# A change to a kernel

A Trainium2 kernel in Tile. Each change is traced through the code before it is run; then its result is given, and at the end why.

## The inputs

From the reference program:

~~~python
kernel_name = 'mk_decoder_postln_d2_seqx_r8_086ed8'
~~~

The reference program's inputs, by name, type and shape:

~~~text
x: float32 [32, 56, 128]
ctx_1024: float32 [32, 1500, 128]
L0_attn_wq: float32 [128, 128]
L0_attn_bq: float32 [128]
L0_attn_wk: float32 [128, 128]
L0_attn_bk: float32 [128]
L0_attn_wv: float32 [128, 128]
L0_attn_bv: float32 [128]
L0_attn_wo: float32 [128, 128]
L0_attn_bo: float32 [128]
L0_xattn_Wk: float32 [128, 128]
L0_xattn_Wv: float32 [128, 128]
L0_xattn_bv: float32 [128]
L0_xattn_Wq: float32 [128, 128]
L0_xattn_bq: float32 [128]
L0_xattn_Wo: float32 [128, 128]
L0_xattn_bo: float32 [128]
L0_ffn_w_up: float32 [8, 512, 128]
L0_ffn_w_down: float32 [8, 128, 512]
L0_ffn_b_up: float32 [8, 512]
L0_ffn_b_down: float32 [8, 128]
L0_ffn_w_router: float32 [8, 128]
L1_attn_ln_g: float32 [128]
L1_attn_ln_b: float32 [128]
L1_attn_mix_w: float32 [128, 1, 3]
L1_attn_mix_b: float32 [128]
L1_attn_Wi: float32 [128, 128]
L1_attn_bi: float32 [128]
L1_attn_Wsin: float32 [128, 32]
L1_attn_bsin: float32 [32]
L1_attn_Wd: float32 [128, 32]
L1_attn_bd: float32 [32]
L1_attn_Wsel: float32 [128, 32]
L1_attn_bsel: float32 [32]
L1_attn_Wso: float32 [32, 128]
L1_attn_bso: float32 [128]
L1_attn_Wg: float32 [128, 128]
L1_attn_bg: float32 [128]
L1_attn_Wout: float32 [128, 128]
L1_attn_bout: float32 [128]
L1_xattn_ln_gamma: float32 [128]
L1_xattn_ln_beta: float32 [128]
L1_xattn_w_q: float32 [128, 1024]
L1_xattn_w_kv: float32 [128, 2048]
L1_xattn_w_out: float32 [1024, 128]
L1_xattn_b_out: float32 [128]
L1_xattn_gate: float32 [1]
L1_ffn_shared_gate: float32 [256, 128]
L1_ffn_shared_up: float32 [256, 128]
L1_ffn_shared_down: float32 [128, 256]
L1_ffn_gate_w: float32 [8, 128, 256]
L1_ffn_up_w: float32 [8, 128, 256]
L1_ffn_down_w: float32 [8, 256, 128]
L1_ffn_router_w: float32 [8, 128]
L1_ffn_routing_bias: float32 [8]
~~~

## The kernel

This version passes the check below.

~~~python
import math
from contextlib import ExitStack
import concourse.bass as bass
import concourse.tile as tile
from concourse import mybir
from concourse.masks import make_identity
from concourse._compat import with_exitstack
F32 = mybir.dt.float32
AF = mybir.ActivationFunctionType
ALU = mybir.AluOpType
AX = mybir.AxisListType
B, S, D, SK = 32, 56, 128, 1500
G = 4
NG = B // G
T = G * S
NJ = G // 2
TP = 2 * S
H0, DH0, WIN = 16, 8, 32
H1, DH1 = 16, 64
E = 8
U0, U1 = 512, 256
SD = 32
PK, CK = 125, 12
NS, CS = 3, 4
EPS = 1e-5
NEG = -1.0e30
SQ = [
    "wq0", "wk0", "wv0", "wo0", "xq0", "xk0", "xv0", "xo0", "wi1", "wg1", "wout1",
]
C_SIN = len(SQ) * D
C_DEC = C_SIN + SD
C_SEL = C_DEC + SD
C_R0 = C_SEL + SD
C_R1 = C_R0 + E
N_SQ = C_R1 + E
VEC = [
    "bq0", "bk0", "bv0", "xbq0", "xbv0", "lng1", "lnb1", "mixb1", "mw0", "mw1", "mw2",
    "bi1", "bg1", "bso1", "xg1", "xb1",
]
C_BUP = len(VEC)
N_VEC = C_BUP + E * U0 // D
SVEC = ["bsin1", "bdec1", "bsel1"]
ROW = ["bo0", "xbo0", "bout1", "xbo1"]
C_RB = len(ROW) * D
C_GATE = C_RB + E
N_ROW = C_GATE + 1
@with_exitstack
def decoder_kernel(
    ctx: ExitStack,
    tc: tile.TileContext,
    x: bass.AP,
    mem: bass.AP,
    sq_w: bass.AP,
    vecs: bass.AP,
    svecs: bass.AP,
    rows: bass.AP,
    wup0: bass.AP,
    wdn0: bass.AP,
    bdn0: bass.AP,
    wso1: bass.AP,
    heads1: bass.AP,
    shared1: bass.AP,
    gate1: bass.AP,
    up1: bass.AP,
    down1: bass.AP,
    out: bass.AP,
):
    nc = tc.nc
    PSUM = bass.MemoryType.PSUM
    P = 128
    const = ctx.enter_context(tc.tile_pool(name="const", bufs=1))
    p_sc = ctx.enter_context(tc.tile_pool(name="p_sc", bufs=4, space=PSUM))
    p_tr = ctx.enter_context(tc.tile_pool(name="p_tr", bufs=2, space=PSUM))
    p_mm = ctx.enter_context(tc.tile_pool(name="p_mm", bufs=2, space=PSUM))
    def bank(pool, tag):
        return pool.tile([P, 512], F32, tag=tag, name=tag)
    ident = const.tile([P, P], F32, name="ident")
    make_identity(nc, ident)
    vec = const.tile([P, N_VEC], F32, name="vec")
    nc.sync.dma_start(vec, vecs)
    sq = const.tile([P, N_SQ], F32, name="sq")
    for lo, hi in ((0, 4 * D), (4 * D, 8 * D), (8 * D, N_SQ)):
        nc.sync.dma_start(sq[:, lo:hi], sq_w[:, lo:hi])
    row = const.tile([P, N_ROW], F32, name="row")
    nc.sync.dma_start(row, rows.to_broadcast([P, N_ROW]))
    svec = const.tile([SD, len(SVEC)], F32, name="svec")
    nc.sync.dma_start(svec, svecs)
    wso = const.tile([SD, D], F32, name="wso")
    nc.sync.dma_start(wso, wso1)
    bdn = const.tile([E, D], F32, name="bdn")
    nc.sync.dma_start(bdn, bdn0)
    wup = const.tile([P, E * U0], F32, name="wup")
    wdn = const.tile([P, E * U0], F32, name="wdn")
    w_sh = const.tile([P, 3 * U1], F32, name="w_sh")
    w_g1 = const.tile([P, E * U1], F32, name="w_g1")
    w_u1 = const.tile([P, E * U1], F32, name="w_u1")
    w_d1 = const.tile([P, E * U1], F32, name="w_d1")
    m1 = const.tile([P, H1, D], F32, name="m1")
    n1 = const.tile([P, H1, D], F32, name="n1")
    def sqw(name):
        i = SQ.index(name)
        return sq[:, i * D : (i + 1) * D]
    def vcol(name):
        i = VEC.index(name)
        return vec[:, i : i + 1]
    def rowb(name):
        i = ROW.index(name)
        return row[:TP, i * D : (i + 1) * D]
    hmask = const.tile([P, H0], F32, name="hmask")
    nc.gpsimd.memset(hmask, 1.0)
    nc.gpsimd.affine_select(
        out=hmask, in_=hmask, compare_op=ALU.is_ge, fill=0.0, base=0,
        pattern=[[-DH0, H0]], channel_multiplier=1,
    )
    nc.gpsimd.affine_select(
        out=hmask, in_=hmask, compare_op=ALU.is_ge, fill=0.0, base=DH0 - 1,
        pattern=[[DH0, H0]], channel_multiplier=-1,
    )
    wmask = const.tile([TP, TP], F32, name="wmask")
    nc.gpsimd.memset(wmask, 0.0)
    for base, step, mult in ((WIN, -1, 1), (WIN, 1, -1)):
        nc.gpsimd.affine_select(
            out=wmask, in_=wmask, compare_op=ALU.is_ge, fill=NEG, base=base,
            pattern=[[step, TP]], channel_multiplier=mult,
        )
    nc.gpsimd.affine_select(
        out=wmask[:, :S], in_=wmask[:, :S], compare_op=ALU.is_ge, fill=NEG,
        base=S - 1, pattern=[[0, S]], channel_multiplier=-1,
    )
    nc.gpsimd.affine_select(
        out=wmask[:, S:], in_=wmask[:, S:], compare_op=ALU.is_ge, fill=NEG,
        base=-S, pattern=[[0, S]], channel_multiplier=1,
    )
    eid = const.tile([TP, NJ, E], F32, name="eid")
    nc.gpsimd.iota(
        eid, pattern=[[0, NJ], [1, E]], base=0, channel_multiplier=0,
        allow_small_or_imprecise_dtypes=True,
    )
    eid_far = const.tile([TP, NJ, E], F32, name="eid_far")
    nc.gpsimd.tensor_scalar(eid_far, eid, float(E), None, ALU.add)
    mhalf = const.tile([P, 1], F32, name="mhalf")
    nc.gpsimd.memset(mhalf, -0.5)
    tgate = const.tile([P, 1], F32, name="tgate")
    nc.scalar.activation(tgate, row[:, C_GATE : C_GATE + 1], AF.Tanh)
    gbias = const.tile([TP, D], F32, name="gbias")
    nc.gpsimd.tensor_scalar(gbias, rowb("xbo1"), tgate[:TP], None, ALU.mult)
    with tc.tile_pool(name="setup", bufs=1) as setup:
        hw = setup.tile([P, 4, H1 // 2, D], F32, name="hw")
        nc.gpsimd.dma_start(hw, heads1)
        nc.gpsimd.dma_start(wup, wup0)
        nc.gpsimd.dma_start(wdn, wdn0)
        for dst, a, b, sc in ((m1, 0, 1, DH1**-0.5), (n1, 2, 3, 1.0)):
            for q in range(2):
                for par in range(2):
                    ps = bank(p_mm, "mm")
                    r0 = par * DH1
                    for i in range(4):
                        nc.tensor.matmul(
                            ps[:, i * D : (i + 1) * D],
                            lhsT=hw[r0 : r0 + DH1, a, 4 * q + i, :],
                            rhs=hw[r0 : r0 + DH1, b, 4 * q + i, :],
                            start=True, stop=True,
                        )
                    nc.vector.tensor_scalar_mul(
                        dst[:, 8 * q + par : 8 * q + 8 : 2, :],
                        ps.rearrange("p (h d) -> p h d", h=4), sc,
                    )
    nc.gpsimd.dma_start(w_sh, shared1)
    nc.gpsimd.dma_start(w_g1, gate1)
    nc.gpsimd.dma_start(w_u1, up1)
    nc.gpsimd.dma_start(w_d1, down1)
    mempool = ctx.enter_context(tc.tile_pool(name="mem", bufs=G))
    big = ctx.enter_context(tc.tile_pool(name="big", bufs=4))
    wide = ctx.enter_context(tc.tile_pool(name="wide", bufs=7))
    tok = ctx.enter_context(tc.tile_pool(name="tok", bufs=8))
    hid = ctx.enter_context(tc.tile_pool(name="hid", bufs=2))
    one = ctx.enter_context(tc.tile_pool(name="one", bufs=1))
    two = ctx.enter_context(tc.tile_pool(name="two", bufs=2))
    tiny = ctx.enter_context(tc.tile_pool(name="tiny", bufs=4))
    def big_tile():
        return big.tile([P, H0 * TP], F32, tag="big", name="big")
    def wide_tile():
        return wide.tile([P, T], F32, tag="wide", name="wide")
    def tok_tile():
        return tok.tile([TP, D], F32, tag="tok", name="tok")
    def pair(t, j):
        return t[:, j * TP : (j + 1) * TP]
    def linear(lhsT, rhs, n, m=P, pool=p_mm, tag="mm"):
        ps = bank(pool, tag)
        nc.tensor.matmul(ps[:m, :n], lhsT=lhsT, rhs=rhs, start=True, stop=True)
        return ps[:m, :n]
    def affine(out, in_, bias, scale=1.0):
        nc.scalar.activation(out, in_, AF.Identity, bias=bias, scale=scale)
    def transposed(tiles):
        ps = bank(p_tr, "tr")
        for j, t in enumerate(tiles):
            nc.tensor.transpose(pair(ps, j), t, ident[:TP, :TP])
        return ps[:, :T]
    def to_features(tiles):
        t = wide_tile()
        nc.any.tensor_copy(t, transposed(tiles))
        return t
    def normalize(r):
        st = tiny.tile([TP, 6], F32, tag="st", name="st")
        nc.vector.bn_stats(st, r)
        mv = tiny.tile([TP, 2], F32, tag="mv", name="mv")
        nc.vector.bn_aggr(mv, st)
        rs = tiny.tile([TP, 1], F32, tag="rs", name="rs")
        nc.gpsimd.tensor_scalar(rs, mv[:, 1:2], EPS, None, ALU.add)
        nc.gpsimd.tensor_tensor(rs, rs, mhalf[:TP], ALU.pow)
        y = tok_tile()
        nc.vector.tensor_scalar(y, r, mv[:, 0:1], rs, ALU.subtract, ALU.mult)
        return y
    def plus(a, b):
        r = tok_tile()
        nc.vector.tensor_tensor(r, a, b, ALU.add)
        return r
    def ahead(a, b):
        r = tok_tile()
        nc.gpsimd.tensor_tensor(r, a, b, ALU.add)
        return r
    def self_attention(xs):
        xT = to_features(xs)
        qT, kT, oT = wide_tile(), wide_tile(), wide_tile()
        affine(qT, linear(sqw("wq0"), xT, T), vcol("bq0"))
        affine(kT, linear(sqw("wk0"), xT, T), vcol("bk0"))
        res = [ahead(t, rowb("bo0")) for t in xs]
        trs = []
        for j in range(NJ):
            v = two.tile([TP, D], F32, tag="v", name="v")
            nc.any.tensor_copy(v, linear(pair(xT, j), sqw("wv0"), D, TP))
            kb = big_tile()
            kb3 = kb.rearrange("p (h k) -> p h k", h=H0)
            nc.gpsimd.tensor_tensor(
                kb3,
                pair(kT, j).unsqueeze(1).to_broadcast([P, H0, TP]),
                hmask.unsqueeze(2).to_broadcast([P, H0, TP]),
                ALU.mult,
            )
            s = big_tile()
            s3 = s[:TP].rearrange("p (h k) -> p h k", h=H0)
            for i in range(4):
                ps = bank(p_sc, "sc")
                w = 4 * TP
                nc.tensor.matmul(
                    ps[:TP, :w], lhsT=pair(qT, j), rhs=kb[:, i * w : (i + 1) * w],
                    start=True, stop=True,
                )
                nc.vector.scalar_tensor_tensor(
                    s3[:, 4 * i : 4 * i + 4, :],
                    ps[:TP, :w].rearrange("p (h k) -> p h k", h=4),
                    DH0**-0.5,
                    wmask.unsqueeze(1).to_broadcast([TP, 4, TP]),
                    ALU.mult, ALU.add,
                )
            mx = tiny.tile([TP, H0], F32, tag="mx16", name="mx16")
            nc.vector.tensor_reduce(mx, s3, AX.X, ALU.max)
            nc.gpsimd.tensor_tensor(
                s3, s3, mx.unsqueeze(2).to_broadcast([TP, H0, TP]), ALU.subtract
            )
            nc.scalar.activation(s[:TP], s[:TP], AF.Exp)
            sm = tiny.tile([TP, H0], F32, tag="sm16", name="sm16")
            nc.vector.tensor_reduce(sm, s3, AX.X, ALU.add)
            nc.vector.reciprocal(sm, sm)
            st = big_tile()
            st3 = st[:TP].rearrange("p (h q) -> p h q", h=H0)
            for i in range(4):
                ps = bank(p_tr, "tr")
                for h in range(4):
                    nc.tensor.transpose(
                        ps[:TP, h * TP : (h + 1) * TP], s3[:, 4 * i + h, :], ident[:TP, :TP]
                    )
                nc.any.tensor_copy(st[:TP, i * 4 * TP : (i + 1) * 4 * TP], ps[:TP, : 4 * TP])
            po = bank(p_mm, "mm")
            for h in range(H0):
                c = slice(h * DH0, (h + 1) * DH0)
                nc.tensor.matmul(po[:TP, c], lhsT=st3[:, h, :], rhs=v[:, c], start=True, stop=True)
            o = two.tile([TP, D], F32, tag="o", name="o")
            nc.vector.tensor_tensor(
                o.rearrange("p (h d) -> p h d", h=H0),
                po[:TP, :D].rearrange("p (h d) -> p h d", h=H0),
                sm.unsqueeze(2).to_broadcast([TP, H0, DH0]),
                ALU.mult,
            )
            trs.append(o)
        affine(oT, transposed(trs), vcol("bv0"))
        return [
            normalize(plus(linear(pair(oT, j), sqw("wo0"), D, TP), res[j])) for j in range(NJ)
        ]
    def attend_scores(qT, n, mT):
        mx = tiny.tile([P, NS], F32, tag="mx", name="mx")
        banks = []
        w = CS * PK
        for k in range(NS):
            ps = bank(p_sc, "sc")
            nc.tensor.matmul(
                ps[:n, :w], lhsT=qT, rhs=mT[:, k * w : (k + 1) * w], start=True, stop=True
            )
            nc.vector.tensor_reduce(mx[:n, k : k + 1], ps[:n, :w], AX.X, ALU.max)
            banks.append(ps)
        nm = tiny.tile([P, 1], F32, tag="nm", name="nm")
        nc.vector.tensor_reduce(nm[:n], mx[:n], AX.X, ALU.max, negate=True)
        pr = big_tile()
        for k in range(NS):
            nc.scalar.activation(
                pr[:n, k * w : (k + 1) * w], banks[k][:n, :w], AF.Exp, bias=nm[:n]
            )
        return pr
    def attend_values(pr, n, mN):
        pt = big_tile()[:PK, : CK * P].rearrange("p (c q) -> p c q", c=CK)
        for k in range(NS):
            ps = bank(p_tr, "tr")
            ps3 = ps[:PK].rearrange("p (c q) -> p c q", c=CS)
            for c in range(CS):
                lo = (k * CS + c) * PK
                nc.tensor.transpose(ps3[:, c, :n], pr[:n, lo : lo + PK], ident[:n, :n])
            dst = pt[:, k * CS : (k + 1) * CS, :n]
            if k == 0:
                nc.scalar.copy(dst, ps3[:, :, :n])
            else:
                nc.vector.tensor_copy(dst, ps3[:, :, :n])
        po = bank(p_mm, "mm")
        for c in range(CK):
            nc.tensor.matmul(
                po[:n, : D + 1], lhsT=pt[:, c, :n], rhs=mN[:, c, :],
                start=(c == 0), stop=(c == CK - 1),
            )
        rz = tiny.tile([P, 1], F32, tag="rz", name="rz")
        nc.vector.reciprocal(rz[:n], po[:n, D : D + 1])
        o = two.tile([P, D], F32, tag="ao", name="ao")
        nc.scalar.activation(o[:n], po[:n, :D], AF.Copy, scale=rz[:n])
        return o
    def attend_out(o, n, dst):
        ps = bank(p_tr, "tr")
        nc.tensor.transpose(ps[:, :n], o[:n], ident[:n, :n])
        nc.vector.tensor_copy(dst, ps[:, :n])
    def attend_all(tiles, n):
        pr, o = {}, {}
        for t in range(len(tiles) + 2):
            if t < len(tiles):
                queries, (mT, _), _ = tiles[t]
                pr[t] = attend_scores(queries(), n, mT)
            if 0 <= t - 1 < len(tiles):
                o[t - 1] = attend_values(pr.pop(t - 1), n, tiles[t - 1][1][1])
            if 0 <= t - 2:
                attend_out(o.pop(t - 2), n, tiles[t - 2][2]())
    def load_context(b):
        mN = mempool.tile([PK, CK, D + 1], F32, tag="mN", name="mN")
        nc.gpsimd.memset(mN[:, :, D : D + 1], 1.0)
        nc.sync.dma_start(mN[:, :, :D], mem[b].rearrange("(p c) d -> p c d", p=PK))
        mT = mempool.tile([P, CK * PK], F32, tag="mT", name="mT")
        w = CS * PK
        for k in range(NS):
            ps = bank(p_tr, "tr")
            for c in range(CS):
                nc.tensor.transpose(
                    ps[:, c * PK : (c + 1) * PK], mN[:, k * CS + c, :D], ident[:PK, :PK]
                )
            nc.any.tensor_copy(mT[:, k * w : (k + 1) * w], ps[:, :w])
        return mT, mN
    def cross_attention_0(xs, mems):
        xT = to_features(xs)
        qp, qT, oT, vT = wide_tile(), wide_tile(), wide_tile(), wide_tile()
        affine(qp, linear(sqw("xq0"), xT, T), vcol("xbq0"))
        nc.scalar.mul(qT, linear(sqw("xk0"), qp, T), 1.0 / math.sqrt(D))
        res = [ahead(t, rowb("xbo0")) for t in xs]
        cols = [slice(b * S, (b + 1) * S) for b in range(G)]
        attend_all(
            [(lambda c=c: qT[:, c], m, lambda c=c: oT[:, c]) for c, m in zip(cols, mems)], S
        )
        affine(vT, linear(sqw("xv0"), oT, T), vcol("xbv0"))
        return [
            normalize(plus(linear(pair(vT, j), sqw("xo0"), D, TP), res[j])) for j in range(NJ)
        ]
    def top2(lg):
        def col(tag):
            return tiny.tile([TP, NJ], F32, tag=tag, name=tag, bufs=2)
        def all_(tag):
            return tiny.tile([TP, NJ, E], F32, tag=tag, name=tag, bufs=2)
        def wide_of(c):
            return c.unsqueeze(2).to_broadcast([TP, NJ, E])
        picks = []
        for n in range(2):
            m = col(f"m{n}")
            nc.vector.tensor_reduce(m, lg, AX.X, ALU.max)
            eq = all_("eq")
            nc.vector.tensor_tensor(eq, lg, wide_of(m), ALU.is_equal)
            nc.vector.scalar_tensor_tensor(eq, eq, -float(E), eid_far, ALU.mult, ALU.add)
            first = col("first")
            nc.vector.tensor_reduce(first, eq, AX.X, ALU.min)
            hot = all_(f"hot{n}")
            nc.vector.tensor_tensor(hot, eid, wide_of(first), ALU.is_equal)
            if n == 0:
                rest = all_("rest")
                nc.vector.scalar_tensor_tensor(rest, hot, NEG, lg, ALU.mult, ALU.add)
                lg = rest
            picks.append((m, hot))
        return picks
    def mix(picks, weights):
        w = tiny.tile([TP, NJ, E], F32, tag="wmix", name="wmix", bufs=2)
        t = tiny.tile([TP, NJ, E], F32, tag="wtmp", name="wtmp", bufs=2)
        for dst, (_, hot), p in zip((w, t), picks, weights):
            nc.vector.tensor_tensor(dst, hot, p.unsqueeze(2).to_broadcast([TP, NJ, E]), ALU.mult)
        nc.vector.tensor_tensor(w, w, t, ALU.add)
        return w
    def router(xT, c0):
        ps = bank(p_mm, "mm")
        for j in range(NJ):
            nc.tensor.matmul(
                ps[:TP, j * E : (j + 1) * E], lhsT=pair(xT, j), rhs=sq[:, c0 : c0 + E],
                start=True, stop=True,
            )
        return ps[:TP, : NJ * E].rearrange("p (j e) -> p j e", j=NJ)
    def down(hT, w, nu, j):
        ps = bank(p_mm, "mm")
        for u in range(nu):
            nc.tensor.matmul(
                ps[:TP, :D], lhsT=pair(hT[:, u, :], j), rhs=w[:, u * D : (u + 1) * D],
                start=(u == 0), stop=(u == nu - 1),
            )
        return ps[:TP, :D]
    def experts_0(xs):
        xT = to_features(xs)
        lg = tiny.tile([TP, NJ, E], F32, tag="lg", name="lg", bufs=2)
        nc.vector.tensor_copy(lg, router(xT, C_R0))
        picks = top2(lg)
        p1 = tiny.tile([TP, NJ], F32, tag="p1", name="p1", bufs=2)
        p2 = tiny.tile([TP, NJ], F32, tag="p2", name="p2", bufs=2)
        nc.vector.tensor_tensor(p2, picks[1][0], picks[0][0], ALU.subtract)
        nc.scalar.activation(p2, p2, AF.Exp)
        nc.vector.tensor_scalar_add(p1, p2, 1.0)
        nc.vector.reciprocal(p1, p1)
        nc.vector.tensor_tensor(p2, p2, p1, ALU.mult)
        w = mix(picks, (p1, p2))
        wT = two.tile([E, T], F32, tag="wT", name="wT")
        ps = bank(p_mm, "mm")
        for j in range(NJ):
            nc.tensor.matmul(
                pair(ps[:E], j), lhsT=w[:, j, :], rhs=ident[:TP, :TP], start=True, stop=True
            )
        nc.vector.tensor_copy(wT, ps[:E, :T])
        acc = [plus(linear(pair(wT, j), bdn, D, TP), xs[j]) for j in range(NJ)]
        nu = U0 // D
        for e in range(E):
            hT = hid.tile([P, nu, T], F32, tag="hT", name="hT")
            for u in range(nu):
                lo = e * U0 + u * D
                nc.scalar.activation(
                    hT[:, u, :],
                    linear(wup[:, lo : lo + D], xT, T, P, p_sc, "sc"),
                    AF.Gelu,
                    bias=vec[:, C_BUP + e * nu + u : C_BUP + e * nu + u + 1],
                )
            for j in range(NJ):
                nc.vector.scalar_tensor_tensor(
                    acc[j], down(hT, wdn[:, e * U0 : (e + 1) * U0], nu, j),
                    w[:, j, e : e + 1], acc[j], ALU.mult, ALU.add,
                )
        return [normalize(a) for a in acc]
    def recurrent_mixer(xs):
        res = []
        for t in xs:
            r = tok_tile()
            nc.vector.scalar_tensor_tensor(r, t, 2.0, rowb("bout1"), ALU.mult, ALU.add)
            res.append(r)
        hp = one.tile([P, G, S + 2], F32, tag="hp", name="hp")
        nc.gpsimd.memset(hp[:, :, 0 : S + 2 : S + 1], 0.0)
        ps = transposed([normalize(t) for t in xs])
        affine(
            hp[:, :, 1 : S + 1], ps.rearrange("p (b s) -> p b s", b=G),
            vcol("lnb1"), vcol("lng1"),
        )
        mT = wide_tile()
        m3 = mT.rearrange("p (b s) -> p b s", b=G)
        nc.vector.tensor_scalar(
            m3, hp[:, :, 0:S], vcol("mw0"), vcol("mixb1"), ALU.mult, ALU.add
        )
        for k in (1, 2):
            nc.vector.scalar_tensor_tensor(
                m3, hp[:, :, k : k + S], vcol(f"mw{k}"), m3, ALU.mult, ALU.add
            )
        u, g = wide_tile(), wide_tile()
        nc.scalar.activation(u, linear(sqw("wi1"), mT, T), AF.Tanh, bias=vcol("bi1"))
        nc.scalar.activation(g, linear(sqw("wg1"), mT, T), AF.Sigmoid, bias=vcol("bg1"))
        def state_in(c0, func, i):
            t = one.tile([SD, T], F32, tag=f"s{i}", name=f"s{i}")
            nc.scalar.activation(
                t, linear(sq[:, c0 : c0 + SD], mT, T, SD), func, bias=svec[:, i : i + 1]
            )
            return t
        xst = state_in(C_SIN, AF.Tanh, 0)
        dec = state_in(C_DEC, AF.Sigmoid, 1)
        sel = state_in(C_SEL, AF.Sigmoid, 2)
        new = one.tile([SD, T], F32, tag="new", name="new")
        nc.vector.tensor_scalar(new, dec, -1.0, 1.0, ALU.mult, ALU.add)
        nc.vector.tensor_tensor(new, new, xst, ALU.mult)
        nc.vector.memset(dec.rearrange("p (b s) -> p b s", b=G)[:, :, 0:1], 0.0)
        sta = one.tile([SD, T], F32, tag="sta", name="sta")
        nc.vector.tensor_tensor_scan(sta, dec, new, 0.0, ALU.mult, ALU.add)
        nc.vector.tensor_tensor(sta, sta, sel, ALU.mult)
        z = wide_tile()
        nc.vector.scalar_tensor_tensor(
            z, linear(wso, sta, T), vcol("bso1"), u, ALU.add, ALU.subtract
        )
        nc.vector.tensor_tensor(z, z, g, ALU.mult)
        nc.vector.tensor_tensor(z, z, u, ALU.add)
        return [
            normalize(plus(linear(pair(z, j), sqw("wout1"), D, TP), res[j])) for j in range(NJ)
        ]
    def cross_attention_1(xs, mems):
        res = [ahead(t, gbias) for t in xs]
        xT = wide_tile()
        affine(xT, transposed([normalize(t) for t in xs]), vcol("xb1"), vcol("xg1"))
        nq = H1 * S
        nt = nq // P
        qTs, oTs, outs = {}, {}, {}
        def make_queries(b):
            qT = two.tile([P, nq], F32, tag="qT", name="qT")
            w = nq // 2
            for half in range(2):
                ps = bank(p_mm, "mm")
                for h in range(H1 // 2):
                    nc.tensor.matmul(
                        ps[:, h * S : (h + 1) * S],
                        lhsT=m1[:, half * (H1 // 2) + h, :],
                        rhs=xT[:, b * S : (b + 1) * S],
                        start=True, stop=True,
                    )
                nc.any.tensor_copy(qT[:, half * w : (half + 1) * w], ps[:, :w])
            qTs[b] = qT
        def project(j):
            ps = bank(p_mm, "mm")
            for h in range(H1):
                nc.tensor.matmul(
                    ps[:, :TP], lhsT=n1[:, h, :], rhs=oTs[j][:, :, h * S : (h + 1) * S],
                    start=(h == 0), stop=(h == H1 - 1),
                )
            yT = two.tile([P, TP], F32, tag="yT", name="yT")
            nc.any.tensor_copy(yT, ps[:, :TP])
            ps = bank(p_tr, "tr")
            nc.tensor.transpose(ps[:TP, :D], yT, ident)
            r = tok_tile()
            nc.vector.scalar_tensor_tensor(
                r, ps[:TP, :D], tgate[:TP], res[j], ALU.mult, ALU.add
            )
            outs[j] = normalize(r)
        def queries(b, t):
            if t == 0 and b == 0:
                make_queries(0)
            if t == nt - 2 and b + 1 < G:
                make_queries(b + 1)
            return qTs[b][:, t * P : (t + 1) * P]
        def output(b, t):
            j, i = divmod(b, 2)
            if t == 0 and i == 0:
                if j > 0:
                    project(j - 1)
                oTs[j] = one.tile([P, 2, nq], F32, tag="oT", name="oT")
            return oTs[j][:, i, t * P : (t + 1) * P]
        attend_all(
            [
                (lambda b=b, t=t: queries(b, t), mems[b], lambda b=b, t=t: output(b, t))
                for b in range(G) for t in range(nt)
            ],
            P,
        )
        project(NJ - 1)
        return [outs[j] for j in range(NJ)]
    def experts_1(xs):
        xT = to_features(xs)
        lg = tiny.tile([TP, NJ, E], F32, tag="lg", name="lg", bufs=2)
        nc.vector.tensor_tensor(
            lg, router(xT, C_R1),
            row[:TP, C_RB : C_RB + E].unsqueeze(1).to_broadcast([TP, NJ, E]), ALU.add,
        )
        nc.scalar.activation(lg, lg, AF.Sigmoid)
        picks = top2(lg)
        p1 = tiny.tile([TP, NJ], F32, tag="p1", name="p1", bufs=2)
        p2 = tiny.tile([TP, NJ], F32, tag="p2", name="p2", bufs=2)
        nc.vector.tensor_tensor(p2, picks[0][0], picks[1][0], ALU.add)
        nc.vector.reciprocal(p2, p2)
        nc.vector.tensor_tensor(p1, picks[0][0], p2, ALU.mult)
        nc.vector.tensor_tensor(p2, picks[1][0], p2, ALU.mult)
        w = mix(picks, (p1, p2))
        nu = U1 // D
        def hidden(wg, wu):
            hT = hid.tile([P, U0 // D, T], F32, tag="hT", name="hT")[:, :nu, :]
            for u in range(nu):
                nc.scalar.activation(
                    hT[:, u, :], linear(wg[:, u * D : (u + 1) * D], xT, T, P, p_sc, "sc"), AF.Silu
                )
                nc.vector.tensor_tensor(
                    hT[:, u, :], hT[:, u, :], linear(wu[:, u * D : (u + 1) * D], xT, T, P, p_sc, "sc"), ALU.mult
                )
            return hT
        hT = hidden(w_sh[:, :U1], w_sh[:, U1 : 2 * U1])
        acc = [plus(down(hT, w_sh[:, 2 * U1 :], nu, j), xs[j]) for j in range(NJ)]
        for e in range(E):
            c = slice(e * U1, (e + 1) * U1)
            hT = hidden(w_g1[:, c], w_u1[:, c])
            for j in range(NJ):
                nc.vector.scalar_tensor_tensor(
                    acc[j], down(hT, w_d1[:, c], nu, j), w[:, j, e : e + 1], acc[j],
                    ALU.mult, ALU.add,
                )
        return [normalize(a) for a in acc]
    def begin(g):
        xs = []
        for j in range(NJ):
            t = tok_tile()
            nc.sync.dma_start(t, x[g * T + j * TP : g * T + (j + 1) * TP, :])
            xs.append(t)
        mems = [load_context(g * G + b) for b in range(G)]
        return self_attention(xs), mems
    xs, mems = begin(0)
    for g in range(NG):
        xs = cross_attention_0(xs, mems)
        xs = experts_0(xs)
        xs = recurrent_mixer(xs)
        xs = cross_attention_1(xs, mems)
        if g + 1 < NG:
            following, mems = begin(g + 1)
        ys = experts_1(xs)
        for j in range(NJ):
            nc.sync.dma_start(out[g * T + j * TP : g * T + (j + 1) * TP, :], ys[j])
        if g + 1 < NG:
            xs = following
def _packed(i):
    import numpy as np
    a = {k: np.asarray(v) for k, v in i.items()}
    f = np.float32
    def units(w):
        e, u, d = w.shape
        return w.reshape(e, u // D, D, d).transpose(2, 0, 1, 3).reshape(D, -1)
    def heads(w):
        return w.reshape(H1 // 2, 2 * DH1, D).transpose(1, 0, 2)
    sq = [
        a["L0_attn_wq"].T, a["L0_attn_wk"].T, a["L0_attn_wv"].T, a["L0_attn_wo"].T,
        a["L0_xattn_Wq"].T, a["L0_xattn_Wk"], a["L0_xattn_Wv"].T, a["L0_xattn_Wo"].T,
        a["L1_attn_Wi"], a["L1_attn_Wg"], a["L1_attn_Wout"],
        a["L1_attn_Wsin"], a["L1_attn_Wd"], a["L1_attn_Wsel"],
        a["L0_ffn_w_router"].T, a["L1_ffn_router_w"].T,
    ]
    mw = a["L1_attn_mix_w"]
    vec = [
        a["L0_attn_bq"], a["L0_attn_bk"], a["L0_attn_bv"], a["L0_xattn_bq"], a["L0_xattn_bv"],
        a["L1_attn_ln_g"], a["L1_attn_ln_b"], a["L1_attn_mix_b"],
        mw[:, 0, 0], mw[:, 0, 1], mw[:, 0, 2],
        a["L1_attn_bi"], a["L1_attn_bg"], a["L1_attn_bso"],
        a["L1_xattn_ln_gamma"], a["L1_xattn_ln_beta"],
    ]
    row = [
        a["L0_attn_bo"], a["L0_xattn_bo"], a["L1_attn_bout"], a["L1_xattn_b_out"],
        a["L1_ffn_routing_bias"], a["L1_xattn_gate"],
    ]
    kvT = a["L1_xattn_w_kv"].T
    inner = H1 * DH1
    packed = {
        "x": a["x"].reshape(B * S, D),
        "mem": a["ctx_1024"],
        "sq_w": np.concatenate(sq, 1),
        "vecs": np.concatenate(
            [np.stack(vec, 1), a["L0_ffn_b_up"].reshape(E * U0 // D, D).T], 1
        ),
        "svecs": np.stack([a["L1_attn_bsin"], a["L1_attn_bd"], a["L1_attn_bsel"]], 1),
        "rows": np.concatenate(row)[None, :],
        "wup0": a["L0_ffn_w_up"].transpose(2, 0, 1).reshape(D, -1),
        "wdn0": units(a["L0_ffn_w_down"].transpose(0, 2, 1)),
        "bdn0": a["L0_ffn_b_down"],
        "wso1": a["L1_attn_Wso"],
        "heads1": np.stack(
            [
                heads(a["L1_xattn_w_q"].T), heads(kvT[:inner]), heads(kvT[inner:]),
                heads(a["L1_xattn_w_out"]),
            ],
            1,
        ),
        "shared1": np.concatenate(
            [
                a["L1_ffn_shared_gate"].T, a["L1_ffn_shared_up"].T,
                units(a["L1_ffn_shared_down"].T[None]),
            ],
            1,
        ),
        "gate1": a["L1_ffn_gate_w"].transpose(1, 0, 2).reshape(D, -1),
        "up1": a["L1_ffn_up_w"].transpose(1, 0, 2).reshape(D, -1),
        "down1": units(a["L1_ffn_down_w"]),
    }
    for k, v in packed.items():
        assert v.dtype == f, k
    return {k: np.ascontiguousarray(v) for k, v in packed.items()}
def kernel(**inputs):
    import concourse.bacc as _bacc
    from concourse.bass_utils import run_bass_kernel_spmd as _run
    nc = _bacc.Bacc("TRN2", target_bir_lowering=False, num_devices=1)
    arrays, args = {}, []
    for name, a in _packed(inputs).items():
        arrays[f"in_{name}_dram"] = a
        args.append(nc.dram_tensor(f"in_{name}_dram", a.shape, F32, kind="ExternalInput").ap())
    args.append(nc.dram_tensor("out_0_dram", (B * S, D), F32, kind="ExternalOutput").ap())
    with tile.TileContext(nc) as tc:
        decoder_kernel(tc, *args)
    r = _run(nc, [arrays], core_ids=[0])
    return r.results[0]["out_0_dram"].reshape(B, S, D)
~~~

## The check

Each version is built for the chip and then run in the instruction-level simulator with its race detector on. The run must end, and the outputs must be finite and agree with the reference within bounds. A version can fail by a data race, a semaphore race, a deadlock, NaN or inf, wrong values, a read of memory that it has not written, or a refusal by the build. The simulator fills memory that was never written with NaN and refuses most reads of bytes that still belong to an earlier tile. Tile gives a tile its slot at its first write; tiles of one tag take their slots in the order in which the code first writes them, while other ready work may be reordered; a deadlock over slots is found when the kernel is built.

## Change 1, to the kernel above

~~~diff
--- before.py
+++ after.py
@@ -170,15 +170,16 @@
     nc.gpsimd.dma_start(w_u1, up1)
     nc.gpsimd.dma_start(w_d1, down1)
     mempool = ctx.enter_context(tc.tile_pool(name="mem", bufs=G))
-    big = ctx.enter_context(tc.tile_pool(name="big", bufs=4))
+    big = ctx.enter_context(tc.tile_pool(name="big", bufs=5))
     wide = ctx.enter_context(tc.tile_pool(name="wide", bufs=7))
-    tok = ctx.enter_context(tc.tile_pool(name="tok", bufs=8))
-    hid = ctx.enter_context(tc.tile_pool(name="hid", bufs=2))
+    tok = ctx.enter_context(tc.tile_pool(name="tok", bufs=12))
     one = ctx.enter_context(tc.tile_pool(name="one", bufs=1))
     two = ctx.enter_context(tc.tile_pool(name="two", bufs=2))
     tiny = ctx.enter_context(tc.tile_pool(name="tiny", bufs=4))
     def big_tile():
         return big.tile([P, H0 * TP], F32, tag="big", name="big")
+    def hidden_tile(nu):
+        return big_tile()[:, : nu * T].rearrange("p (u t) -> p u t", u=nu)
     def wide_tile():
         return wide.tile([P, T], F32, tag="wide", name="wide")
     def tok_tile():
@@ -219,13 +220,14 @@
         r = tok_tile()
         nc.gpsimd.tensor_tensor(r, a, b, ALU.add)
         return r
-    def self_attention(xs):
+    def self_attention(xs, ys):
         xT = to_features(xs)
         qT, kT, oT = wide_tile(), wide_tile(), wide_tile()
         affine(qT, linear(sqw("wq0"), xT, T), vcol("bq0"))
         affine(kT, linear(sqw("wk0"), xT, T), vcol("bk0"))
         res = [ahead(t, rowb("bo0")) for t in xs]
         trs = []
+        yield
         for j in range(NJ):
             v = two.tile([TP, D], F32, tag="v", name="v")
             nc.any.tensor_copy(v, linear(pair(xT, j), sqw("wv0"), D, TP))
@@ -253,6 +255,8 @@
                     wmask.unsqueeze(1).to_broadcast([TP, 4, TP]),
                     ALU.mult, ALU.add,
                 )
+                if i % 2:
+                    yield
             mx = tiny.tile([TP, H0], F32, tag="mx16", name="mx16")
             nc.vector.tensor_reduce(mx, s3, AX.X, ALU.max)
             nc.gpsimd.tensor_tensor(
@@ -262,6 +266,7 @@
             sm = tiny.tile([TP, H0], F32, tag="sm16", name="sm16")
             nc.vector.tensor_reduce(sm, s3, AX.X, ALU.add)
             nc.vector.reciprocal(sm, sm)
+            yield
             st = big_tile()
             st3 = st[:TP].rearrange("p (h q) -> p h q", h=H0)
             for i in range(4):
@@ -271,6 +276,8 @@
                         ps[:TP, h * TP : (h + 1) * TP], s3[:, 4 * i + h, :], ident[:TP, :TP]
                     )
                 nc.any.tensor_copy(st[:TP, i * 4 * TP : (i + 1) * 4 * TP], ps[:TP, : 4 * TP])
+                if i % 2:
+                    yield
             po = bank(p_mm, "mm")
             for h in range(H0):
                 c = slice(h * DH0, (h + 1) * DH0)
@@ -283,10 +290,11 @@
                 ALU.mult,
             )
             trs.append(o)
+            yield
         affine(oT, transposed(trs), vcol("bv0"))
-        return [
-            normalize(plus(linear(pair(oT, j), sqw("wo0"), D, TP), res[j])) for j in range(NJ)
-        ]
+        yield
+        for j in range(NJ):
+            ys.append(normalize(plus(linear(pair(oT, j), sqw("wo0"), D, TP), res[j])))
     def attend_scores(qT, n, mT):
         mx = tiny.tile([P, NS], F32, tag="mx", name="mx")
         banks = []
@@ -334,7 +342,7 @@
         ps = bank(p_tr, "tr")
         nc.tensor.transpose(ps[:, :n], o[:n], ident[:n, :n])
         nc.vector.tensor_copy(dst, ps[:, :n])
-    def attend_all(tiles, n):
+    def attend_all(tiles, n, filler=iter(())):
         pr, o = {}, {}
         for t in range(len(tiles) + 2):
             if t < len(tiles):
@@ -344,6 +352,7 @@
                 o[t - 1] = attend_values(pr.pop(t - 1), n, tiles[t - 1][1][1])
             if 0 <= t - 2:
                 attend_out(o.pop(t - 2), n, tiles[t - 2][2]())
+            next(filler, None)
     def load_context(b):
         mN = mempool.tile([PK, CK, D + 1], F32, tag="mN", name="mN")
         nc.gpsimd.memset(mN[:, :, D : D + 1], 1.0)
@@ -432,7 +441,7 @@
         nc.vector.reciprocal(p1, p1)
         nc.vector.tensor_tensor(p2, p2, p1, ALU.mult)
         w = mix(picks, (p1, p2))
-        wT = two.tile([E, T], F32, tag="wT", name="wT")
+        wT = two.tile([E, T], F32, tag="wT", name="wT", bufs=1)
         ps = bank(p_mm, "mm")
         for j in range(NJ):
             nc.tensor.matmul(
@@ -442,7 +451,7 @@
         acc = [plus(linear(pair(wT, j), bdn, D, TP), xs[j]) for j in range(NJ)]
         nu = U0 // D
         for e in range(E):
-            hT = hid.tile([P, nu, T], F32, tag="hT", name="hT")
+            hT = hidden_tile(nu)
             for u in range(nu):
                 lo = e * U0 + u * D
                 nc.scalar.activation(
@@ -495,7 +504,7 @@
         nc.vector.tensor_scalar(new, dec, -1.0, 1.0, ALU.mult, ALU.add)
         nc.vector.tensor_tensor(new, new, xst, ALU.mult)
         nc.vector.memset(dec.rearrange("p (b s) -> p b s", b=G)[:, :, 0:1], 0.0)
-        sta = one.tile([SD, T], F32, tag="sta", name="sta")
+        sta = xst
         nc.vector.tensor_tensor_scan(sta, dec, new, 0.0, ALU.mult, ALU.add)
         nc.vector.tensor_tensor(sta, sta, sel, ALU.mult)
         z = wide_tile()
@@ -507,7 +516,7 @@
         return [
             normalize(plus(linear(pair(z, j), sqw("wout1"), D, TP), res[j])) for j in range(NJ)
         ]
-    def cross_attention_1(xs, mems):
+    def cross_attention_1(xs, mems, filler):
         res = [ahead(t, gbias) for t in xs]
         xT = wide_tile()
         affine(xT, transposed([normalize(t) for t in xs]), vcol("xb1"), vcol("xg1"))
@@ -563,7 +572,10 @@
                 for b in range(G) for t in range(nt)
             ],
             P,
+            filler,
         )
+        for _ in filler:
+            pass
         project(NJ - 1)
         return [outs[j] for j in range(NJ)]
     def experts_1(xs):
@@ -584,7 +596,7 @@
         w = mix(picks, (p1, p2))
         nu = U1 // D
         def hidden(wg, wu):
-            hT = hid.tile([P, U0 // D, T], F32, tag="hT", name="hT")[:, :nu, :]
+            hT = hidden_tile(nu)
             for u in range(nu):
                 nc.scalar.activation(
                     hT[:, u, :], linear(wg[:, u * D : (u + 1) * D], xT, T, P, p_sc, "sc"), AF.Silu
@@ -604,27 +616,32 @@
                     ALU.mult, ALU.add,
                 )
         return [normalize(a) for a in acc]
-    def begin(g):
+    def first(g, ys):
         xs = []
         for j in range(NJ):
             t = tok_tile()
             nc.sync.dma_start(t, x[g * T + j * TP : g * T + (j + 1) * TP, :])
             xs.append(t)
-        mems = [load_context(g * G + b) for b in range(G)]
-        return self_attention(xs), mems
-    xs, mems = begin(0)
+        yield from self_attention(xs, ys)
+    def contexts(g):
+        return [load_context(g * G + b) for b in range(G)]
+    xs = []
+    for _ in first(0, xs):
+        pass
+    mems = contexts(0)
     for g in range(NG):
         xs = cross_attention_0(xs, mems)
         xs = experts_0(xs)
         xs = recurrent_mixer(xs)
-        xs = cross_attention_1(xs, mems)
+        following = []
+        filler = first(g + 1, following) if g + 1 < NG else iter(())
+        xs = cross_attention_1(xs, mems, filler)
         if g + 1 < NG:
-            following, mems = begin(g + 1)
+            mems = contexts(g + 1)
         ys = experts_1(xs)
         for j in range(NJ):
             nc.sync.dma_start(out[g * T + j * TP : g * T + (j + 1) * TP, :], ys[j])
-        if g + 1 < NG:
-            xs = following
+        xs = following
 def _packed(i):
     import numpy as np
     a = {k: np.asarray(v) for k, v in i.items()}
~~~

### Trace

1. The diff, hunk by hunk.
- Pools: `big` goes from 4 to 5 slots, `tok` from 8 to 12, and pool `hid` is removed. `hidden_tile(nu)` returns a view of a `big` tile.
- `self_attention(xs, ys)` becomes a generator with yields, and its results are appended to `ys`.
- `attend_all` takes `filler` and calls `next(filler, None)` at the end of each trip.
- `wT` gets `bufs=1`. Both expert functions use `hidden_tile`.
- `sta = xst` replaces the separate tile `sta`.
- `cross_attention_1` takes `filler` and drains it after `attend_all`, before `project(NJ - 1)`.
- `begin` is split into `first` (a generator) and `contexts`. The group loop passes `following` and `filler`.

2. SBUF space in bytes per partition, small tiles rounded up to 32.
- const: 512+192+6080+2112+32+512+512 = 9952. Adding `wup`, `wdn` 32768, `w_sh` 3072, three expert weights 24576, `m1`, `n1` 16384 and masks and small tiles 1216 gives 87968.
- mem: 4·(6192+6016) = 48832, running total 136800.
- big: 16·112·4 = 7168, times 5 = 35840, total 172640.
- wide: 7·896 = 6272, total 178912. tok: 12·512 = 6144, total 185056.
- one: `hp` 928, `s0`-`s2` 2688, `new` 896, `oT` 7168 = 11680, total 196736.
- two: `v`, `o`, `ao` 3072, `wT` 896, `qT` 7168, `yT` 896 = 12032, total 208768.
- tiny: eight tags of 4 slots 1280, tags of 2 slots 1216, total 211264.

The Trainium skill's SBUF page gives 224 KiB active less 16 KiB of descriptor scratch, so about 208 KiB. The sum leaves about 1,600. Against the earlier version the change is +7168 +2048 −7168 −896 −896 = +256. `setup` (16384) is closed before these pools open. It fits, though narrowly.

3. How many times does the filler stop, and does it finish? `attend_all` in `cross_attention_1` has 4·7 = 28 tiles, so 30 trips. The generator yields once before the j loop, six times per j (i=1, i=3, after `sm`, i=1, i=3, after `trs.append`), and once after `affine(oT, ...)`: 1+12+1 = 14 yields. The fifteenth `next`, on trip t=14, appends both results and ends. Later calls return None. `following` therefore holds two tiles before it is used.

4. Tag `big`: can the interleaving hold more than 5 slots? On trip t, `pr[t]` is written while `pr[t-1]` is live; then `attend_values` writes `pt`. That makes 3, and after it only `pr[t]` remains. The filler's tiles that survive a yield are:
- after i=1 of the scores: `kb`, `s` (2);
- after i=3 and after the softmax: `s` only, since `kb` has been read for the last time;
- after i=1 of the transposes: `s`, `st` (2);
- after i=3: `st` only;
- after `trs.append`: none.

The peak is 3+2 = 5 with 5 slots, met on the attention part of trips 2, 5, 8 and 11. Inside a filler step the peak is `pr[t]` plus two. Scores live in PSUM until `pr`, so nothing else takes a slot.

5. Could slots still close a cycle at exactly 5? Tiles of one tag are first written in code order, and slots come from a free pool. Take the earliest instruction not yet done: everything before it has finished, so each tile last used before it can be released, and no later tile of the tag can hold a slot. With at most 5 live in code order, that instruction can always proceed. `s` outliving several `pr`/`pt` pairs does not matter for a free pool. No deadlock follows here.

6. `tok`, 12 slots. In `cross_attention_1` the start holds `xs` 2, `res` 2 and normalised tiles 2 = 6, then only `res` 2. The filler adds `x` tiles 2 and its own `res` 2, peak 6. At the end of the filler there are `res` 2, filler `res`, one or two finished results and a `plus` tile, below 8. `project(0)` is called on trip 16, when output for b=2 starts. In `experts_1`: `xs` 2, `following` 2, `acc` 2 and results 2 = 8. All below 12.

7. `wide`, 7 slots. `xT` of the cross attention lives until `make_queries(3)` on trip 19. The filler adds `xT`, `qT`, `kT`, and late on `oT`: at most 5. `oT` is requested early but first written last, with no other `wide` tile written between `kT` and it.

8. Small tags and PSUM. `v` is held by one j at a time (2 slots); `o` holds two until `transposed(trs)` (2 slots); `ao` is a different tag. `sm16` crosses yields once per j; `mx16` crosses none. `wT` with one slot: its readers are the `acc` matmuls of the same call, and the next write comes a group later. For PSUM, every yield falls after the bank has been evacuated: the scores bank by `scalar_tensor_tensor`, the transpose bank by `tensor_copy`, `po` by the write of `o`. The three `sc` banks of `attend_scores` are read by the Exp calls before the filler runs. No bank is carried across a yield, and an accumulation group (`po` over c, `project` over h) is never interrupted.

9. `sta = xst`: does an input get lost? `new` is multiplied by `xst` before the scan, both on the vector engine with Tile tracking the dependency. The scan reads `dec` and `new` and writes `xst`, which is not one of its inputs. `sel` and `wso` then read the new value, as intended. Shape [SD, T] is unchanged.

10. `hidden_tile`: 4·224 = 896 columns, or 2·224 = 448, of 1792. Every `hT[:, u, :]` is written in full before `down` reads it, so no old bytes are read. Only one such tile is live in code order at a time.

11. Python names and order. `first` has its own local `xs`; the outer list is `ys`, so `first(0, xs)` fills the outer one. The default `filler=iter(())` is shared but always empty. The last group uses an empty iterator and leaves `xs = []` unused. `contexts(g + 1)` is traced after all uses of the old four contexts, so `mN` and `mT` get their 4 slots; `contexts(0)` comes before `cross_attention_0`. Arithmetic of each element is unchanged.

12. Weighing. No value changes, no unwritten read and no illegal operand was found. The riskiest access is the fifth `big` slot on a trip where `pr[t]`, `pr[t-1]`, `pt` meet `kb` and `s`; `tc.tile_pool(name="big", bufs=5)` closes it with the count exactly met. The remaining doubt is the roughly 1,600 bytes of SBUF headroom. The forecast is that the version passes.

Verdict before the run: it passes the check (chance of passing: 88 in 100).

### Result

The version passed the check.

## Why change 1 passed

A near version deadlocked:

~~~text
DeadlockException: Deadlock detected!
Tile mN_3026 (needed by I-3027, InstMemset from kernel.py::357) is waiting for a slot of tag 'mN' (without tag= or offset=, a tile's tag is its name) of pool 'mem' (bufs=4); all of that tag's slots are held by mN_398, mN_420, mN_442, mN_464.
Tile hp_6793 (needed by I-6794, InstMemset from kernel.py::475) is waiting for a slot of tag 'hp' (without tag= or offset=, a tile's tag is its name) of pool 'one' (bufs=1); all of that tag's slots are held by hp_3912.
[cut]
~~~

From that version to this one:

~~~diff
--- before.py
+++ after.py
@@ -171,8 +171,7 @@
     nc.gpsimd.dma_start(w_d1, down1)
     mempool = ctx.enter_context(tc.tile_pool(name="mem", bufs=G))
-    big = ctx.enter_context(tc.tile_pool(name="big", bufs=4))
+    big = ctx.enter_context(tc.tile_pool(name="big", bufs=5))
     wide = ctx.enter_context(tc.tile_pool(name="wide", bufs=7))
     tok = ctx.enter_context(tc.tile_pool(name="tok", bufs=12))
-    hid = ctx.enter_context(tc.tile_pool(name="hid", bufs=2))
     one = ctx.enter_context(tc.tile_pool(name="one", bufs=1))
     two = ctx.enter_context(tc.tile_pool(name="two", bufs=2))
@@ -180,4 +179,6 @@
     def big_tile():
         return big.tile([P, H0 * TP], F32, tag="big", name="big")
+    def hidden_tile(nu):
+        return big_tile()[:, : nu * T].rearrange("p (u t) -> p u t", u=nu)
     def wide_tile():
         return wide.tile([P, T], F32, tag="wide", name="wide")
@@ -451,5 +452,5 @@
         nu = U0 // D
         for e in range(E):
-            hT = hid.tile([P, nu, T], F32, tag="hT", name="hT")
+            hT = hidden_tile(nu)
             for u in range(nu):
                 lo = e * U0 + u * D
@@ -596,5 +597,5 @@
         nu = U1 // D
         def hidden(wg, wu):
-            hT = hid.tile([P, U0 // D, T], F32, tag="hT", name="hT")[:, :nu, :]
+            hT = hidden_tile(nu)
             for u in range(nu):
                 nc.scalar.activation(
~~~

The tightest place is tag `big`. On trips 2, 5, 8 and 11 of `attend_all`, the attention part holds `pr[t]`, `pr[t-1]` and `pt`, while the filler is parked at a yield holding `kb` and `s`, or `s` and `st`. That is five tiles live in code order, and `big = ctx.enter_context(tc.tile_pool(name="big", bufs=5))` provides exactly five.

The near version had `bufs=4`. There `pt` needs a fifth slot, and each of the four holders still has a reader that comes later in code order. On trips 2 and 8 the last readers of `kb` need nothing from `pt`, so they may be reordered ahead and free a slot. On trips 5 and 11 the last readers of `s` need `tr` banks, and tiles of one tag are first written in code order: the third `tr` bank of `attend_values` comes before them and waits for a copy into `pt`, so that wait is unbreakable.

The printed part of the message names only `mN` and `hp`. These are likely the victims: `mN_3026` waits for the four contexts `mN_398` to `mN_464`, whose readers in the stuck cross attention cannot finish. The `big` line is likely in the cut part.

Removing `hid` pays for the slot: it frees 7168 bytes, the size of one `big` tile. `hidden_tile` can borrow from `big` because, in code order, expert tiles are requested only where no attention tile is live. With `hid` kept as well, the sum would be 218496 bytes, above the roughly 208 KiB that the Trainium skill's SBUF page leaves (not run).

On a chip. No chip run of this version is shown, and a pass in the simulator leaves that open.

The trace in hindsight. Step 4 decided it: five live tiles against five slots, and the recount agrees, trips 2, 5, 8 and 11 included. Step 5 supplied the ordering argument.

Step 2 is false at "4·(6192+6016) = 48832": under its own rounding to 32, `mN` takes 6208, so 48896. The total is 211328 and about 1,500 bytes remain.

Step 6 is false at "xs 2, following 2, acc 2 and results 2 = 8": `xs` is last read by the `plus` that forms `acc`, so the peak is 5. Its "normalised tiles 2 = 6" and "peak 6" are each one too high in the same way: `xs[0]` is last read by its own `normalize`, and the filler's first `x` tile by its own `ahead`, so both peaks are 5.

Step 8 is false at "`sm16` crosses yields once per j": each `sm` crosses three yields.

None changes the outcome. The pass settles the doubt over space and slots for this build.

To carry over. When a generator is interleaved with a loop that uses the same pool tag, count the tiles it holds at each yield, add the loop's own peak, and compare the sum with `bufs`; compare as well its peak inside a step plus the tiles that the loop holds there.
